# A change to a kernel

A Trainium2 kernel in raw Bass. Each change is traced through the code before it is run; then its result is given, and at the end why.

## The inputs

From the reference program:

~~~python
kernel_name = 'mk_xattn_ffn_d1_seqx_r4_ed9e60'
~~~

The reference program's inputs, by name, type and shape:

~~~text
x: float32 [2, 1024, 256]
ctx_1024: float32 [2, 154, 256]
L0_xattn_Wq: float32 [16, 256, 16]
L0_xattn_bq: float32 [16, 16]
L0_xattn_Wk: float32 [16, 256, 16]
L0_xattn_bk: float32 [16, 16]
L0_xattn_Wv: float32 [16, 256, 16]
L0_xattn_bv: float32 [16, 16]
L0_xattn_Wo: float32 [256, 256]
L0_xattn_bo: float32 [256]
L0_ffn_router_w: float32 [8, 256]
L0_ffn_w1: float32 [8, 1024, 256]
L0_ffn_w2: float32 [8, 256, 1024]
~~~

## The kernel

This version passes the check below. Parts that the changes do not touch are left out, as marked.

~~~python
import math
import numpy as np
import concourse.bass as bass
from concourse import mybir
from contextlib import ExitStack, nullcontext
B, S, D = 2, 1024, 256
KEYS = 154
HEADS, DK = 16, 16
E, HID = 8, 1024
TOK = B * S
P = 128
TILES = TOK // P
KC = D // P
REM = KEYS - P
GH = P // DK
GROUPS = HEADS // GH
QUADS = HEADS // 4
PAIRED = HEADS // 2
MACROS = TILES // 2
PAIR = 2 * P
PAIRS = (2 * TOK + E * (PAIR - 1)) // PAIR
SLOTS = 2 * PAIRS
ROW = D + 2
PICKS = 2 * TILES
HJ = HID // P
W1, W2 = KC * HID, HJ * D
WB = W1 + W2
# ... lines 28 to 34 stand in the diff
    rows = nc.dram_tensor("rows", [TOK + P, ROW], fp32).ap()
    kd = nc.dram_tensor("kd", [B, 2, 32, PAIRED, 2 * KEYS], fp32).ap()
    qd = nc.dram_tensor("qd", [3, 2, 32, PAIRED, PAIR], fp32).ap()
    md = nc.dram_tensor("md", [3, 4 * PAIRED, PAIR], fp32).ap()
    with ExitStack() as ctx:
        def sb(name, shape, dt=fp32):
            return ctx.enter_context(nc.sbuf_tensor(name, shape, dt))
        def sem(name):
            return ctx.enter_context(nc.semaphore(name))
        id_sb = sb("id_sb", [P, P])
        mask_sb = sb("mask_sb", [P, GH])
        before_sb = sb("before_sb", [P, P])
        before_bf = sb("before_bf", [P, P], bf16)
        ones_bf = sb("ones_bf", [P, P], bf16)
        em8_sb = sb("em8_sb", [P, E])
        count_sb = sb("count_sb", [P, P])
        tilecode_sb = sb("tilecode_sb", [P, PICKS])
        lane_sb = sb("lane_sb", [P, 1])
        wq_sb = sb("wq_sb", [P, KC, D])
        wo_sb = sb("wo_sb", [P, KC, D])
        rw_sb = sb("rw_sb", [P, KC, E])
        bq_sb = sb("bq_sb", [P, GROUPS])
        bq4_sb = sb("bq4_sb", [P, GROUPS])
        bk_sb = sb("bk_sb", [P, GROUPS])
# ... lines 59 to 72 left out
        n0 = B * PAIRED * 2 * KEYS
        KS = kb_part(0, (B, PAIRED, 2 * KEYS), "b p k", b=B, p=PAIRED)
        n1 = n0 + B * PAIRED * P
        KR = kb_part(n0, (B, PAIRED, P), "b p k", b=B, p=PAIRED)
        n2 = n1 + 3 * PAIRED * PAIR
        QS = kb_part(n1, (3, PAIRED, PAIR), "u p n", u=3, p=PAIRED)
        n3 = n2 + 2 * 2 * GROUPS * PAIR
        Q2 = kb_part(n2, (2, 2, GROUPS, PAIR), "u s g n", u=2, s=2, g=GROUPS)
        KMW = GROUPS * 2 * KEYS
        KM = [KB[:, n1 + (1 + b) * PAIRED * PAIR:n1 + (1 + b) * PAIRED * PAIR + 2 * KMW]
              .rearrange("p (s g a k) -> p s g a k", s=2, g=GROUPS, a=2) for b in range(B)]
        VP = sb("VP", [P, (B + 2) * 768 + 5 * 4 * P])
        V_all = VP[:, 0:B * VW].rearrange("p (b v) -> p b v", b=B)
        V_main = V_all[:, :, 0:HEADS * 32].rearrange("p b (h c) -> p b h c", h=HEADS)
        V_rest = V_all[:, :, HEADS * 32:VW].rearrange("p b (q c) -> p b q c", q=QUADS)
        o1 = B * VW
        OTs = VP[:, o1:o1 + QUADS * PAIR].rearrange("p (q n) -> p q n", q=QUADS)
        wraw1 = VP[:, 0:2 * W1].rearrange("p (e w) -> p e w", e=2)
        big = sb("big", [P, 2 * (HEADS * KEYS + HEADS * P)])
        PTm = big[:, 0:HEADS * PAIR].rearrange("p (h n) -> p h n", h=HEADS)
        PTr = big[:, HEADS * PAIR:(HEADS + QUADS) * PAIR].rearrange("p (q n) -> p q n", q=QUADS)
        ctx_sb = big[:, 0:KC * B * KEYS].rearrange("p (c n) -> p c n", c=KC)
        wk_sb = big[:, 1024:1024 + KC * D].rearrange("p (c n) -> p c n", c=KC)
        wv_sb = big[:, 2048:2048 + KC * D].rearrange("p (c n) -> p c n", c=KC)
# ... lines 97 to 102 stand in the diff
        xnT = sb("xnT", [P, KC, PAIR])
        qf = sb("qf", [P, GROUPS, PAIR])
        mx = sb("mx", [P, 2, 2, PAIRED])
        nm = sb("nm", [P, 2, 2, 2, PAIRED], f32r)
        nmT = sb("nmT", [4 * PAIRED, PAIR])
        rec = sb("rec", [P, 2, HEADS])
        heads = sb("heads", [P, 2, HEADS, DK])
        OT = sb("OT", [P, GROUPS, PAIR])
        xb = sb("xb", [P, 2, D])
        x1 = sb("x1", [P, 2, 2, D])
        st2 = sb("st2", [P, 2, 2, 6])
        mv2 = sb("mv2", [P, 2, 2, 4])
        xn2 = sb("xn2", [P, 2, 2, D])
        xn2T = sb("xn2T", [P, KC, PAIR])
        zero = sb("zero", [P, ROW])
        wts = sb("wts", [P, TILES, 2])
        r_a, r_b, r_o1, r_o2, r_ex = (sb(n, [P, TILES, E]) for n in ("r_a", "r_b", "r_o1", "r_o2", "r_ex"))
        r_m1 = sb("r_m1", [P, TILES])
        r_m2 = sb("r_m2", [P, TILES])
        r_c = sb("r_c", [P, TILES])
        r_e2 = sb("r_e2", [P, TILES])
        r_s = sb("r_s", [P, TILES])
# ... lines 125 to 151 left out
        t_new = sb("t_new", [1, PAIRS + 1])
        t_used = sb("t_used", [1, 1], i32)
        t_split = sb("t_split", [1, PAIRS], i32)
        XG = big[:, WB:WB + 4 * ROW].rearrange("p (u c) -> p u c", u=4)
        xgT = sb("xgT", [P, 2, 2, KC, PAIR], f32r)
        wrow = sb("wrow", [P, 4, 2, 4])
        gtok = sb("gtok", [P, 4], i32)
        rowtok = sb("rowtok", [P, 4, 2], i32)
        o5 = WB + 4 * ROW
        hid = big[:, o5:o5 + HID * 2].rearrange("p (b n) -> p b n", b=4)
        HTb = sb("HTb", [P, HT], f32r)
        hidT = [part.rearrange("p (s j n) -> p s j n", s=2, j=HJ)
                for part in (HTb[:, :], KB[:, 2 * W1 + 4 * W2:2 * W1 + 4 * W2 + HT])]
        o6 = o5 + HID * 2
        ys = big[:, o6:o6 + 4 * D].rearrange("p (u d) -> p u d", u=4)
        y_low = big[:, o6 + 4 * D:o6 + 6 * D].rearrange("p (h d) -> p h d", h=2)
        ps_s = [ctx.enter_context(nc.psum_tensor(f"ps_s{u}", [P, 2, 512], fp32)) for u in range(2)]
        ps_t = [ctx.enter_context(nc.psum_tensor(f"ps_t{u}", [P, 512], fp32)) for u in range(2)]
        ps_a = ctx.enter_context(nc.psum_tensor("ps_a", [P, 512], fp32))
        ps_c = ctx.enter_context(nc.psum_tensor("ps_c", [P, 512], fp32))
        ps_v = [ps_t[1], ps_t[0]]
        ld_k, ld_v, ld_q, ld_w, ld_c, ld_xa, ld_xb, ld_x0, ld_x1 = (sem(n) for n in
# ... lines 174 to 180 stand in the diff
        ks_loaded = [sem(f"ks_loaded{b}") for b in range(B)]
        v_psum, v_made = sem("v_psum"), sem("v_made")
        st1_made, mv1_made, var1_made, rstd1_made = (sem(n) for n in ("st1_made", "mv1_made", "var1_made", "rstd1_made"))
        xn_made, xnT_psum, xnT_made = sem("xn_made"), sem("xnT_psum"), sem("xnT_made")
        q_psum, qf_made, q_hi_made, q_lo_made = sem("q_psum"), sem("qf_made"), sem("q_hi_made"), sem("q_lo_made")
        qd_stored = [sem(f"qd_stored{u}") for u in range(3)]
        md_stored = [sem(f"md_stored{u}") for u in range(3)]
        qs_loaded = [sem(f"qs_loaded{u}") for u in range(3)]
        nm_loaded = [sem(f"nm_loaded{u}") for u in range(3)]
        s_psum, mx_made, nm_hi, nm_made, nmT_psum, nmT_made = (sem(n) for n in
            ("s_psum", "mx_made", "nm_hi", "nm_made", "nmT_psum", "nmT_made"))
        g_psum, p_made, pv_psum, o_made = sem("g_psum"), sem("p_made"), sem("pv_psum"), sem("o_made")
        bT_psum, rec_made, heads_made, hT_psum, OT_made = (sem(n) for n in
            ("bT_psum", "rec_made", "heads_made", "hT_psum", "OT_made"))
        xb_made, wo_psum, x1_made = sem("xb_made"), sem("wo_psum"), sem("x1_made")
        x1_stored = [sem(f"x1_stored{u}") for u in range(2)]
        xr_stored = [sem(f"xr_stored{u}") for u in range(2)]
        st2_made, mv2_made, var2_made, rstd2_made, xn2_made = (sem(n) for n in ("st2_made", "mv2_made", "var2_made", "rstd2_made", "xn2_made"))
        xn2T_psum, xn2T_made, lg_psum, lg_made = (sem(n) for n in ("xn2T_psum", "xn2T_made", "lg_psum", "lg_made"))
        r_step, r_shift, r_exp, pick_made, rank_psum = (sem(n) for n in ("r_step", "r_shift", "r_exp", "pick_made", "rank_psum"))
        at_slot_made, at_lane_made, coded_made, codes_psum = (sem(n) for n in
            ("at_slot_made", "at_lane_made", "coded_made", "codes_psum"))
        lane_made, code_made, pairs_made = sem("lane_made"), sem("code_made"), sem("pairs_made")
        w1_loaded, w1_hi, w1_lo = sem("w1_loaded"), sem("w1_hi"), sem("w1_lo")
        w2_loaded, w2_hi, w2_lo = sem("w2_loaded"), sem("w2_hi"), sem("w2_lo")
        xg_loaded = [sem(f"xg_loaded{u}") for u in range(2)]
        xgT_psum, xgT_made, gtok_made, wr1, wrow_made = (sem(n) for n in
            ("xgT_psum", "xgT_made", "gtok_made", "wr1", "wrow_made"))
        up_psum, hid_made, hidT_lo, xgT_hi = (sem(n) for n in
            ("up_psum", "hid_made", "hidT_lo", "xgT_hi"))
        down_psum, low_made, ys_made, added = sem("down_psum"), sem("low_made"), sem("ys_made"), sem("added")
        dve_passed, pool_passed = sem("dve_passed"), sem("pool_passed")
# ... lines 213 to 244 left out
        def _(sp):
            sp.dma_start(ctx_sb, ctxT.rearrange("(c p) n -> p c n", p=P)).then_inc(ld_k, 16)
            sp.dma_start(wk_sb, wk.rearrange("(c p) n -> p c n", p=P)).then_inc(ld_k, 16)
            sp.dma_start(bk_sb[:, :], bk.rearrange("(g p) -> p g", p=P),
                         allow_slow_non_contiguous=True).then_inc(ld_k, 16)
            sp.dma_start(mask_sb[:, :], headmask).then_inc(ld_k, 16)
            sp.dma_start(wv_sb, wv.rearrange("(c p) n -> p c n", p=P)).then_inc(ld_v, 16)
            sp.dma_start(bv_sb[:, :], bv.unsqueeze(0).to_broadcast([P, D])).then_inc(ld_v, 16)
            sp.dma_start(before_sb[:, :], before).then_inc(ld_c, 16)
            sp.dma_start(em8_sb[:, :], em8).then_inc(ld_c, 16)
            sp.dma_start(count_sb[:, :], count).then_inc(ld_c, 16)
            sp.dma_start(tilecode_sb[:, :], tilecode).then_inc(ld_c, 16)
            sp.dma_start(lane_sb[:, :], lane).then_inc(ld_c, 16)
# ... lines 258 to 302 left out
                    sp.wait_ge(w2_lo, e - 1)
                if e:
                    sp.wait_ge(w2_loaded, 16 * e)
                sp.dma_start(wraw2[:, e % 2, :], wexp[e, :, W1:WB]).then_inc(w2_loaded, 16)
            load_expert(0)
            sp.wait_ge(wts_made, 1)
            sp.dma_start(rows[0:TOK, D:D + 2].rearrange("(t p) c -> p t c", p=P), wts[:, :, :],
                         allow_slow_non_contiguous=True).then_inc(wts_stored, 16)
            load_expert(1)
            for u in range(2):
                sp.wait_ge(xg_loaded[u], 32)
            for e in range(2, E):
                load_expert(e)
        @block.gpsimd
        def _(pool):
            pool.memset(ones_bf[:, :], 1.0).then_inc(const_made, 1)
            pool.memset(half_sb[:, :], -0.5).then_inc(const_made, 1)
            pool.memset(zero[:, :], 0.0).then_inc(zero_made, 1)
            pool.memset(V_all[:, :, :], 0.0).then_inc(v_zeroed, 1)
            pool.wait_ge(zero_made, 1)
            pool.tensor_copy(KR[:, :, :, :].rearrange("z b p k -> z (b p k)").rearrange("z (n k) -> z n k", k=2 * P),
                             zero[:, 0:2 * P].unsqueeze(1).to_broadcast([P, B * PAIRED // 2, 2 * P])).then_inc(kr_zeroed, 1)
# ... lines 325 to 332 stand in the diff
                    pool.sem_inc(pool_passed, 1)
            def rstd(m, stats, made, rstd_made):
                pool.wait_ge(made, m + 1)
                pool.tensor_tensor(stats[:, m % 2, :, 3], stats[:, m % 2, :, 2],
                                   half_sb[:, 0:1].to_broadcast([P, 2]), ALU.pow).then_inc(rstd_made, 1)
            def norm1(m):
                u = m % 2
                pool.wait_ge(rstd1_made, m + 1)
                if m >= 2:
                    pool.wait_ge(xnT_psum, m - 1)
                for i in range(2):
                    pool.tensor_scalar(xn[:, u, i, :], xs[:, 2 * m + i, :], mv1[:, u, i, 0:1], mv1[:, u, i, 3:4],
                                       ALU.subtract, ALU.mult).then_inc(xn_made, 1)
            def norm2(m):
                u = m % 2
                rstd(m, mv2, var2_made, rstd2_made)
                pool.wait_ge(rstd2_made, m + 1)
                if m >= 2:
                    pool.wait_ge(xr_stored[u], 16 * (m // 2))
                    pool.wait_ge(xn2T_psum, m - 1)
                for i in range(2):
                    pool.tensor_scalar(xn2[:, u, i, :], x1[:, u, i, :], mv2[:, u, i, 0:1], mv2[:, u, i, 3:4],
# ... lines 355 to 362 left out
            def residual(m):
                if m >= 1:
                    pool.wait_ge(x1_made, 2 * m)
                pool.tensor_tensor(xb[:, :, :], xs[:, 2 * m:2 * m + 2, :],
                                   bo_sb[:, :].unsqueeze(1).to_broadcast([P, 2, D]), ALU.add).then_inc(xb_made, 1)
            def keys_read(b):
                pool.wait_ge(kd_stored[b], 64)
                pool.dma_start(KS[0:32, b, :, :], kd[b, 0, :, :, :]).then_inc(ks_loaded[b], 16)
                pool.dma_start(KS[32:96, b, :, :], kd[b, :, :, :, :].rearrange("s l p k -> (s l) p k")).then_inc(ks_loaded[b], 16)
            def queries_read(m):
                u = m % 3
                pool.wait_ge(qd_stored[u], 64 * (m // 3 + 1))
                if m >= 3:
                    pool.wait_ge(g_psum, 10 * (m - 2))
                if m in (1, 2):
                    pool.wait_ge(kd_stored[m - 1], 64)
                pool.dma_start(QS[0:64, u, :, :], qd[u, :, :, :, :].rearrange("s l p n -> (s l) p n")).then_inc(qs_loaded[u], 16)
                pool.dma_start(QS[64:96, u, :, :], qd[u, 0, :, :, :]).then_inc(qs_loaded[u], 16)
            def maxima_read(m):
                u = m % 3
                pool.wait_ge(md_stored[u], 16 * (m // 3 + 1))
                if m >= 3:
                    pool.wait_ge(g_psum, 10 * (m - 2))
                pool.dma_start(QS[96:100, u, :, :], md[u, :, :].rearrange("(r q) n -> r q n", q=PAIRED)).then_inc(nm_loaded[u], 16)
            for m in range(2):
                rstd(m, mv1, var1_made, rstd1_made)
# ... lines 389 to 394 stand in the diff
                if has(0):
                    maxima_read(m)
                if has(2):
                    queries_read(m + 2)
                if has(3):
                    low_queries(m + 3)
                if m == -3:
                    keys_read(1)
                if m >= -2 and has(4):
                    rstd(m + 4, mv1, var1_made, rstd1_made)
                    norm1(m + 4)
                if has(0):
                    if m == 0:
                        pool.wait_ge(ld_w, 48)
                    residual(m)
            steps(step)
            pool.wait_ge(ld_c, 80)
            pool.tensor_scalar(lane_1[:, 0:1], lane_sb[:, :], float(TOK + 1), None, ALU.add).then_inc(lane_made, 1)
            pool.tensor_scalar(lane_1[:, 1:2], lane_sb[:, :], -1.0, -float(3 * TOK + 1), ALU.mult, ALU.add).then_inc(lane_made, 1)
            pool.wait_ge(lane_made, 2)
            for k in range(2):
                picks = slice(k * TILES, (k + 1) * TILES)
                pool.tensor_scalar(pick_code[:, picks], tilecode_sb[:, picks], float(P) * (1 - 2 * k),
                                   lane_1[:, k:k + 1], ALU.mult, ALU.add).then_inc(code_made, 1)
# ... lines 419 to 439 left out
            def pair(s, u, i, has):
# ... lines 441 to 445 left out
                for h in range(2):
# ... lines 447 to 449 left out
                    pool.indirect_dma_start(out, bass.IndirectOffsetOnAxis(rowtok[:, u, h:h + 1], 0),
                                            ys[:, 2 * (u % 2) + h, :], None, compute_op=ALU.add).then_inc(added, 16)
# ... lines 452 to 458 left out
        def _(act):
# ... lines 460 to 464 left out
            act.dma_start(id_sb[:, :], ident).then_inc(ld_q, 16)
            act.dma_start(wq_sb[:, :, :], wq.rearrange("(c p) n -> p c n", p=P)).then_inc(ld_q, 16)
            to_cols(bq, bq_sb[:, :]).then_inc(ld_q, 16)
            act.dma_start(xs[:, 2:4, :], xv[:, 2:4, :]).then_inc(ld_x0, 16)
            act.dma_start(bo_sb[:, :], bo.unsqueeze(0).to_broadcast([P, D])).then_inc(ld_w, 16)
# ... lines 470 to 472 left out
            act.wait_ge(ld_q, 48)
            act.mul(bq4_sb[:, :], bq_sb[:, :], DK ** -0.5).then_inc(bq_made, 1)
# ... lines 475 to 480 left out
            def evac_q(m):
# ... lines 482 to 484 left out
                for g in range(GROUPS):
                    last = act.activation(qf[:, g, :], ps_c[:, g * PAIR:(g + 1) * PAIR], ACT.Identity,
                                          bias=bq4_sb[:, g:g + 1], scale=DK ** -0.5)
                last.then_inc(qf_made, 1)
# ... lines 489 to 492 left out
            def evac_maxima(m):
# ... lines 494 to 496 left out
                act.activation(nmT[:, :], ps_c[0:4 * PAIRED, 0:PAIR], ACT.Copy).then_inc(nmT_made, 1)
            def exp(m, j):
# ... lines 499 to 501 left out
                dst = PTr[:, 2 * j:2 * j + 2, :] if j < 2 else PTm[:, 2 * (j - 2):2 * (j - 2) + 2, :]
                act.activation(dst, ps_t[(j + 1) % 2][:, :].rearrange("p (h n) -> p h n", h=2), ACT.Exp).then_inc(p_made, 1)
# ... lines 504 to 509 left out
            def evac_heads(m):
# ... lines 511 to 513 left out
                act.activation(OT[:, :, :], ps_a[:, :].rearrange("p (g n) -> p g n", g=GROUPS), ACT.Copy).then_inc(OT_made, 1)
# ... lines 515 to 554 left out
            def split_w2(e, par):
                act.wait_ge(w2_loaded, 16 * e + 16)
                dst = ws2[:, par, 0, :] if isinstance(par, int) else ws2[:, bass.ds(par, 1), 0, :].squeeze(1)
                act.activation(dst, raw(wraw2, e, slice(0, W2)), ACT.Copy).then_inc(w2_hi, 1)
# ... lines 559 to 603 left out
        def _(dve):
# ... lines 605 to 607 left out
                    dve.sem_inc(dve_passed, 1)
            def x_tile(t):
                return xs[:, t, :] if isinstance(t, int) else xs[:, bass.ds(t, 1), :].squeeze(1)
            def statistics1(m):
                u = m % 2
                if m >= 2:
                    dve.wait_ge(xn_made, 2 * (m - 1))
                for i in range(2):
                    if m == 0:
                        dve.wait_ge((ld_xa, ld_xb)[i], 16)
                    dve.bn_stats(st1[:, u, i, :], xs[:, 2 * m + i, :]).then_inc(st1_made, 1)
                for i in range(2):
                    dve.wait_ge(st1_made, 2 * m + i + 1)
                    dve.bn_aggr(mv1[:, u, i, 0:2], st1[:, u, i, :]).then_inc(mv1_made, 1)
                dve.wait_ge(mv1_made, 2 * m + 2)
                dve.tensor_scalar(mv1[:, u, :, 2], mv1[:, u, :, 1], EPS, None, ALU.add).then_inc(var1_made, 1)
            statistics1(0)
            dve.wait_ge(ld_k, 64)
            dve.tensor_reduce(mask2[:, :], mask_sb[:, :].rearrange("p (r a) -> p a r", a=2), AX.X, ALU.add).then_inc(mask_made, 1)
            dve.wait_ge(k_psum, 1)
            for g in range(GROUPS):
                dve.tensor_scalar(KT[:, g, :], ps_s[0][:, g, 0:B * KEYS], bk_sb[:, g:g + 1], None,
# ... lines 630 to 635 stand in the diff
                    dve.tensor_scalar(KM[b][:, 0, :, a, :], src, mask2[:, a:a + 1], None, ALU.mult).then_inc(km_hi, 1)
                for a in range(2):
                    dve.wait_ge(km_hi, 2 * b + a + 1)
                    dve.scalar_tensor_tensor(KM[b][:, 1, :, a, :], src, mask2[:, a:a + 1],
# ... lines 640 to 650 stand in the diff
            masked_keys(1)
            def values(b):
                dve.wait_ge(v_psum, b + 1)
                bank = ps_v[b]
                dve.tensor_tensor(V_main[:, b, :, 0:DK], bank[:, 0:D].rearrange("p (h c) -> p h c", h=HEADS),
                                  bv_sb[:, :].rearrange("p (h c) -> p h c", h=HEADS), ALU.add).then_inc(v_made, 1)
                for j in range(4):
                    lanes = slice(32 * j, 32 * j + REM)
                    rest = bank[lanes, D:2 * D].rearrange("p (q j c) -> p q j c", j=4, c=DK)
                    bvr = bv_sb[lanes, :].rearrange("p (q j c) -> p q j c", j=4, c=DK)
                    dve.tensor_tensor(V_rest[lanes, b, :, 32 * j:32 * j + DK], rest[:, :, j, :], bvr[:, :, j, :],
                                      ALU.add).then_inc(v_made, 1)
            dve.wait_ge(ld_v, 32)
            dve.wait_ge(v_zeroed, 2)
            for j in range(4):
                dve.memset(V_rest[32 * j:32 * j + REM, :, :, 32 * j + DK:32 * j + DK + 1], 1.0).then_inc(v_made, 1)
            for b in range(B):
                values(b)
# ... lines 669 to 675 stand in the diff
                dve.wait_ge(s_psum, 8 * m + n + 1)
                dve.tensor_reduce(mx[:, i, :, 2 * k:2 * k + 2].rearrange("p a b -> p b a"),
                                  ps_s[n % 2][:, :, 0:2 * KEYS].rearrange("p b (h k) -> p b h k", h=2),
                                  AX.X, ALU.max).then_inc(mx_made, 1)
            def negatives(m):
                src = mx[:, :, :, :].rearrange("p i a q -> p (i a) q")
                hi, lo = (nm[:, :, :, s, :].rearrange("p i a q -> p (i a) q") for s in range(2))
                dve.wait_ge(mx_made, 8 * m + 8)
                if m >= 1:
                    dve.wait_ge(nmT_psum, m)
                dve.tensor_scalar(hi, src, -1.0, None, ALU.mult).then_inc(nm_hi, 1)
                dve.wait_ge(nm_hi, m + 1)
                dve.scalar_tensor_tensor(lo, src, -1.0, hi.bitcast(fp32),
                                         ALU.mult, ALU.subtract).then_inc(nm_made, 1)
            def normalise(m, i):
                dve.wait_ge(bT_psum, 2 * m + i + 1)
                turned = (ps_a, ps_c)[i][:, :].rearrange("p (h c) -> p h c", h=HEADS)
                dve.reciprocal(rec[:, i, :], turned[:, :, DK]).then_inc(rec_made, 1)
                dve.wait_ge(rec_made, 2 * m + i + 1)
                if m >= 1:
                    dve.wait_ge(hT_psum, m)
                dve.tensor_tensor(heads[:, i, :, :], turned[:, :, 0:DK],
                                  rec[:, i, :].unsqueeze(2).to_broadcast([P, HEADS, DK]), ALU.mult).then_inc(heads_made, 1)
            def add_residual(m, i):
# ... lines 700 to 705 left out
                dve.tensor_tensor(x1[:, u, i, :], (ps_a, ps_c)[i][:, 0:D], xb[:, i, :], ALU.add).then_inc(x1_made, 1)
            def statistics2(m):
# ... lines 708 to 715 left out
                dve.tensor_scalar(mv2[:, u, :, 2], mv2[:, u, :, 1], EPS, None, ALU.add).then_inc(var2_made, 1)
# ... lines 717 to 748 left out
            bc_t = lambda a: a.unsqueeze(2).to_broadcast(wide)
            bc_e = lambda a: a.unsqueeze(1).to_broadcast(wide)
# ... lines 751 to 753 left out
            def top(src, m, o):
                then(dve.tensor_reduce(m, src, AX.X, ALU.max))
                then(dve.tensor_tensor(r_b[:, :, :], src, bc_t(m), ALU.is_ge))
                then(dve.tensor_tensor(r_b[:, :, :], r_b[:, :, :], bc_e(em8_sb[:, :]), ALU.mult))
                then(dve.tensor_reduce(r_c[:, :], r_b[:, :, :], AX.X, ALU.min))
                then(dve.tensor_tensor(o, bc_e(em8_sb[:, :]), bc_t(r_c[:, :]), ALU.is_equal))
            def first_tables():
                wide = [1, PAIRS + 1, E]
                then(dve.tensor_tensor(t_cmp[:, :, :], count_sb[0:1, 0:PAIRS + 1].unsqueeze(2).to_broadcast(wide),
                                       r_st[0:1, :].unsqueeze(1).to_broadcast(wide), ALU.is_ge))
                then(dve.tensor_reduce(t_e[:, :], t_cmp[:, :, :], AX.X, ALU.add))
                then(dve.scalar_tensor_tensor(t_sum[:, :], t_e[:, 1:PAIRS + 1], float(E), t_e[:, 0:PAIRS],
                                              ALU.mult, ALU.add))
                then(dve.tensor_scalar(t_pair[:, :], t_sum[:, :], -float(E + 1), None, ALU.add))
                then(dve.memset(t_new[:, 0:1], 0.0))
                then(dve.tensor_tensor(t_sum[:, :], t_e[:, 1:PAIRS + 1], t_e[:, 0:PAIRS], ALU.subtract))
                then(dve.scalar_tensor_tensor(t_new[:, 1:PAIRS + 1], t_e[:, 1:PAIRS + 1], -1.0, t_sum[:, :],
                                              ALU.add, ALU.mult))
                then(dve.scalar_tensor_tensor(t_split[:, :], t_new[:, 0:PAIRS], float(E), t_new[:, 1:PAIRS + 1],
                                              ALU.mult, ALU.add))
            top(LG[:, :, :], r_m1[:, :], r_o1[:, :, :])
            dve.tensor_tensor(r_a[:, :, :], LG[:, :, :], bc_t(r_m1[:, :]), ALU.subtract).then_inc(r_shift, 1)
            then(dve.scalar_tensor_tensor(r_rank[:, 0:TILES, :], r_o1[:, :, :], -3e38, LG[:, :, :], ALU.mult, ALU.add))
# ... lines 777 to 779 left out
            dve.tensor_tensor(r_pick[:, 0:TILES, :], r_o1[:, :, :], r_o2[:, :, :], ALU.add).then_inc(pick_made, 1)
            dve.wait_ge(r_exp, 2)
            then(dve.tensor_reduce(r_c[:, :], r_ex[:, :, :], AX.X, ALU.add))
# ... lines 783 to 786 left out
            then(dve.tensor_scalar(r_i[:, :], r_rank[:, TILES, :], float(PAIR - 1), None, ALU.add))
# ... lines 788 to 791 left out
            for n, d in enumerate((1, 2, 4)):
                then(dve.tensor_tensor(r_p[:, 1 - n % 2, 4:4 + E], r_p[:, n % 2, 4:4 + E],
                                       r_p[:, n % 2, 4 - d:4 + E - d], ALU.add))
            then(dve.tensor_tensor(r_st[:, :], r_p[:, 1, 4:4 + E], r_n[:, :], ALU.subtract))
            then(dve.tensor_scalar(r_base[:, :], r_st[:, :], float(PAIR), None, ALU.mult))
            then(dve.tensor_tensor(r_a[:, :, :], r_rank[:, 0:TILES, :], bc_e(r_base[:, :]), ALU.add))
            for k, o in ((0, r_o1), (1, r_o2)):
                then(dve.tensor_tensor(r_b[:, :, :], r_a[:, :, :], o[:, :, :], ALU.mult))
                then(dve.tensor_reduce(r_pos[:, k, :], r_b[:, :, :], AX.X, ALU.add))
# ... lines 801 to 803 left out
            dve.tensor_tensor(at_slot[:, :, :], count_sb[:, 0:SLOTS].unsqueeze(1).to_broadcast([P, PICKS, SLOTS]),
                              slot_f[:, :].unsqueeze(2).to_broadcast([P, PICKS, SLOTS]),
# ... lines 806 to 808 left out
            dve.tensor_tensor(coded[:, :, :], at_slot[:, :, :],
                              pick_code[:, :].unsqueeze(2).to_broadcast([P, PICKS, SLOTS]),
                              ALU.mult).then_inc(coded_made, 1)
            then(dve.scalar_tensor_tensor(lane_f[:, :], slot_f[:, :], -float(P),
                                          r_pos[:, :, :].rearrange("p k t -> p (k t)"), ALU.mult, ALU.add))
            for k in range(4):
                picks = slice(8 * k, 8 * k + 8)
                dve.tensor_tensor(at_lane[:, picks, :], count_sb[:, :].unsqueeze(1).to_broadcast([P, 8, P]),
                                  lane_f[:, picks].unsqueeze(2).to_broadcast([P, 8, P]),
# ... lines 818 to 838 left out
            dve.scalar_tensor_tensor(gtok[:, :], t_a[:, 0:4], -1.0, t_b[:, 0:4], ALU.add, ALU.add).then_inc(gtok_made, 1)
            then(dve.scalar_tensor_tensor(tok_i[:, :], t_a[:, :], -1.0, t_b[:, :], ALU.add, ALU.add))
# ... lines 841 to 847 left out
            def take_rows(s, u, more):
# ... lines 849 to 866 left out
                dve.tensor_tensor(wrow[:, u, :, 3], wrow[:, u, :, 0], wrow[:, u, :, 1], ALU.add).then_inc(wrow_made, 1)
# ... lines 868 to 882 left out
            def pair(s, u, i, has):
# ... lines 884 to 893 left out
                for h in range(2):
# ... lines 895 to 897 left out
                    dve.scalar_tensor_tensor(ys[:, 2 * (u % 2) + h, :], ps_t[h][:, 0:D], wrow[:, u, h, 3:4],
                                             y_low[:, h, :], ALU.mult, ALU.add).then_inc(ys_made, 1)
# ... lines 900 to 905 left out
        def _(pe):
            mm = pe.matmul
            def keep_busy(n):
                for _ in range(n):
                    mm(ps_t[0][:, :].rearrange("p (a n) -> p a n", a=4), ones_bf[:, :],
                       ones_bf[:, :].unsqueeze(1).to_broadcast([P, 4, P]), start=True, stop=True)
            pe.wait_ge(const_made, 2)
            keep_busy(12)
            def xn_transposes(m):
                pe.wait_ge(xn_made, 2 * m + 2)
# ... lines 916 to 921 left out
                for i in range(2):
                    for c in range(KC):
                        last = pe.transpose(ps_c[:, c * PAIR + i * P:c * PAIR + (i + 1) * P],
                                            xn[:, m % 2, i, c * P:(c + 1) * P], id_sb[:, :])
                last.then_inc(xnT_psum, 1)
            def q_product(m):
                pe.wait_ge(xnT_made, m + 1)
                for g in range(GROUPS):
                    for c in range(KC):
                        last = mm(ps_c[:, g * PAIR:(g + 1) * PAIR], wq_sb[:, c, g * P:(g + 1) * P],
                                  xnT[:, c, :], start=c == 0, stop=c == KC - 1)
                last.then_inc(q_psum, 1)
            pe.wait_ge(ld_k, 64)
            for g in range(GROUPS):
                for c in range(KC):
                    last = mm(ps_s[0][:, g, 0:B * KEYS], wk_sb[:, c, g * P:(g + 1) * P], ctx_sb[:, c, :],
                              start=c == 0, stop=c == KC - 1)
            last.then_inc(k_psum, 1)
            pe.wait_ge(ld_q, 48)
            def value_product(b):
                for c in range(KC):
                    mm(ps_v[b][:, 0:D], ctx_sb[:, c, b * KEYS:b * KEYS + P], wv_sb[:, c, :],
                       start=c == 0, stop=c == KC - 1)
                for c in range(KC):
                    for j in range(4):
                        last = mm(ps_v[b][32 * j:32 * j + REM, D:2 * D],
                                  ctx_sb[:, c, b * KEYS + P:(b + 1) * KEYS], wv_sb[:, c, :],
                                  start=c == 0, stop=c == KC - 1)
                last.then_inc(v_psum, 1)
            def scores(m, n):
                i, k, u = n // 4, n % 4, m % 3
                if n == 0:
                    pe.wait_ge(qs_loaded[u], 32 * (m // 3 + 1))
                    if m == 0:
                        pe.wait_ge(ks_loaded[0], 32)
                        pe.wait_ge(k_made, 2)
                    if m == MACROS // B:
                        pe.wait_ge(ks_loaded[1], 32)
                if 8 * m + n >= 2:
                    pe.wait_ge(mx_made, 8 * m + n - 1)
                for j in range(2):
                    p = 2 * k + j
                    last = mm(ps_s[n % 2][:, j, 0:2 * KEYS], QS[0:96, u, p, i * P:(i + 1) * P],
                              KS[0:96, m // (MACROS // B), p, :], start=True, stop=True)
                last.then_inc(s_psum, 1)
            def maxima_transposes(m):
                pe.wait_ge(nm_made, m + 1)
                if m >= 2:
                    pe.wait_ge(x1_made, 2 * (m - 1))
                elif m == 1:
                    pe.wait_ge(qf_made, 4)
                else:
                    pe.wait_ge(qf_made, 3)
                for i in range(2):
# ... lines 976 to 988 stand in the diff
                        pe.wait_ge(p_made, 10 * m - 1)
                elif j == 1:
                    if m >= 2:
                        pe.wait_ge(lg_made, m - 1)
                    if m >= 1:
                        pe.wait_ge(p_made, 10 * m)
                else:
                    pe.wait_ge(p_made, 10 * m + j - 1)
# ... lines 997 to 1006 stand in the diff
                b = m // (MACROS // B)
                bank = (ps_a, ps_c)[n][:, :].rearrange("p (q n) -> p q n", q=2)
                pe.wait_ge(p_made, 10 * m + (6 if n == 0 else 10))
                if n == 0 and m >= 1:
                    pe.wait_ge(x1_made, 2 * m - 1)
                if n == 1:
                    pe.wait_ge(nmT_made, min(m + 2, MACROS))
                    if m == MACROS - 1:
                        pe.wait_ge(x1_made, 2 * m)
                for k in range(2):
                    q = 2 * n + k
                    mm(bank[:, k, :], V_rest[:, b, q, :], PTr[:, q, :], start=True, stop=True, skip_group_check=True)
                    for j in range(4):
                        last = mm(bank[32 * j:32 * j + 32, k, :], V_main[:, b, 4 * q + j, :], PTm[:, 4 * q + j, :],
                                  start=False, stop=True, skip_group_check=True)
                last.then_inc(pv_psum, 1)
            def back_transposes(m, i):
                pe.wait_ge(o_made, 2 * m + 2)
                for q in range(QUADS):
                    last = pe.transpose((ps_a, ps_c)[i][:, q * P:(q + 1) * P], OTs[:, q, i * P:(i + 1) * P], id_sb[:, :])
                last.then_inc(bT_psum, 1)
            def head_transposes(m):
                pe.wait_ge(heads_made, 2 * m + 2)
                for i in range(2):
                    for g in range(GROUPS):
                        last = pe.transpose(ps_a[:, g * PAIR + i * P:g * PAIR + (i + 1) * P],
                                            heads[:, i, g * GH:(g + 1) * GH, :].rearrange("p h c -> p (h c)"), id_sb[:, :])
                last.then_inc(hT_psum, 1)
            def wo_product(m, i):
# ... lines 1036 to 1038 left out
                for g in range(GROUPS):
                    last = mm((ps_a, ps_c)[i][:, 0:D], OT[:, g, i * P:(i + 1) * P], wo_sb[:, g, :],
                              start=g == 0, stop=g == GROUPS - 1)
                last.then_inc(wo_psum, 1)
            def xn2_transposes(m):
                pe.wait_ge(xn2_made, 2 * m + 2)
                pe.wait_ge(p_made, min(10 * (m + 2), 10 * MACROS))
                for i in range(2):
                    for c in range(KC):
                        last = pe.transpose(ps_t[0][:, c * PAIR + i * P:c * PAIR + (i + 1) * P],
                                            xn2[:, m % 2, i, c * P:(c + 1) * P], id_sb[:, :])
                last.then_inc(xn2T_psum, 1)
            def router(m):
                pe.wait_ge(xn2T_made, m + 1)
                for i in range(2):
                    for c in range(KC):
                        last = mm(ps_t[0][:, i * E:(i + 1) * E], xn2T[:, c, i * P:(i + 1) * P], rw_sb[:, c, :],
                                  start=c == 0, stop=c == KC - 1)
                last.then_inc(lg_psum, 1)
            def step(m, has):
                if m == -2:
                    pe.wait_ge(ld_v, 32)
                    for b in range(B):
# ... lines 1062 to 1123 left out
            mm(cols, before_bf[:, :], r_pick[:, :, :], start=True, stop=True)
            for t in range(TILES):
                last = mm(cols[:, t + 1:TILES + 1, :], ones_bf[:, :],
                          r_pick[:, t:t + 1, :].to_broadcast([P, TILES - t, E]),
                          start=False, stop=True, skip_group_check=True)
            last.then_inc(rank_psum, 1)
            pe.wait_ge(coded_made, 1)
            for n in range(PICKS):
                if n % 8 == 0:
                    pe.wait_ge(at_lane_made, n // 8 + 1)
                last = mm(ps_a[:, 0:SLOTS], at_lane[:, n, :], coded[:, n, :], start=n == 0, stop=n == PICKS - 1)
            last.then_inc(codes_psum, 1)
            def row_transposes(s, u):
# ... lines 1137 to 1139 left out
                for h in range(2):
                    for c in range(KC):
                        last = pe.transpose(ps_c[:, c * PAIR + h * P:c * PAIR + (h + 1) * P],
                                            XG[:, 2 * (u % 2) + h, c * P:(c + 1) * P], id_sb[:, :])
                last.then_inc(xgT_psum, 1)
# ... lines 1145 to 1147 left out
            def up(s, u, e, h):
                if h == 0:
                    pe.wait_ge(xgT_made, s + 1)
                for j in range(4 * h, 4 * h + 4):
# ... lines 1152 to 1155 left out
                    for k in range(KC):
                        for n, (a, w) in enumerate(PARTS):
                            last = mm(ps_s[j // 4][:, j // 2 % 2, (j % 2) * PAIR:(j % 2 + 1) * PAIR],
                                      w1[:, w, k, j * P:(j + 1) * P], xgT[:, u % 2, a, k, :],
                                      start=k == 0 and n == 0, stop=k == KC - 1 and n == 2)
                    if j % 2:
                        last.then_inc(up_psum, 1)
            def down(s, u, e):
                par = e % 2
                pe.wait_ge(w2_lo, e + 1)
                for h in range(2):
# ... lines 1167 to 1169 left out
                    for j in range(HJ):
                        if h == 0 and j % 2 == 0:
                            pe.wait_ge(hidT_lo, 4 * s + j // 2 + 1)
                        mm(ps_t[h][:, :].rearrange("p (w d) -> p w d", w=2), hidT[u % 2][:, 0, j, half_rows],
                           w2[:, bass.ds(par, 1), :, j, :].squeeze(1), start=j == 0, stop=j == HJ - 1,
                           skip_group_check=True)
                        last = mm(ps_t[h][:, 0:D], hidT[u % 2][:, 1, j, half_rows],
                                  w2[:, bass.ds(par, 1), 0, j, :].squeeze(1), start=False, stop=j == HJ - 1,
                                  skip_group_check=True)
                    last.then_inc(down_psum, 1)
            keep_busy(20)
            row_transposes(0, 0)
            pe.wait_ge(pairs_made, 1)
            read_used(pe)
            up(0, 0, 0, 0)
            row_transposes(1, 1)
            up(0, 0, 0, 1)
            def pair(s, u, i, has):
                both = pe.value_load(table(t_pair, s), min_val=0, max_val=E * E - 1)
                e0, e1 = both % E, both // E
                if has(1):
                    with if_used(pe, s + 1):
                        up(s + 1, (u + 1) % 4, e1, 0)
                        if has(2):
                            with if_used(pe, s + 2):
                                row_transposes(s + 2, (u + 2) % 4)
                        up(s + 1, (u + 1) % 4, e1, 1)
                down(s, u, e0)
            ff_pairs(pe, pair)
def kernel(x, ctx_1024, L0_xattn_Wq, L0_xattn_bq, L0_xattn_Wk, L0_xattn_bk, L0_xattn_Wv, L0_xattn_bv,
           L0_xattn_Wo, L0_xattn_bo, L0_ffn_router_w, L0_ffn_w1, L0_ffn_w2):
    import concourse.bacc as _bacc
    from concourse.bass_utils import run_bass_kernel_spmd as _run
    def laid(a, *order):
# ... lines 1204 to 1219 stand in the diff
        "bo": laid(L0_xattn_bo),
        "rwT": laid(L0_ffn_router_w, 1, 0),
# ... lines 1222 to 1228 stand in the diff
        "tilecode": np.broadcast_to(np.arange(TILES)[None] - TILES * np.array([[1], [3]]), (P, 2, TILES))
                      .reshape(P, PICKS).astype(np.float32),
        "lane": lanes[:, None].astype(np.float32),
    }
    nc = _bacc.Bacc("TRN2", target_bir_lowering=False, num_devices=1)
    arrays, args = {}, []
    for name, a in data.items():
        arrays[f"in_{name}"] = np.ascontiguousarray(a)
        args.append(nc.dram_tensor(f"in_{name}", a.shape, mybir.dt.from_np(a.dtype), kind="ExternalInput").ap())
    args.append(nc.dram_tensor("result", [TOK + P, D], mybir.dt.float32, kind="ExternalOutput").ap())
    xattn_moe_kernel(nc, *args)
    r = _run(nc, [arrays], core_ids=[0])
    return r.results[0]["result"][0:TOK].reshape(B, S, D)
~~~

## The check

Each version is built for the chip and then run in the instruction-level simulator with its race detector on. The run must end, and the outputs must be finite and agree with the reference within bounds. A version can fail by a data race, a semaphore race, a deadlock, NaN or inf, wrong values, a read of memory that it has not written, or a refusal by the build. The simulator fills memory that was never written with NaN and refuses most reads of bytes that still belong to an earlier tile.

## Change 1, to the kernel above

~~~diff
--- before.py
+++ after.py
@@ -28,7 +28,7 @@
 VW = HEADS * 32 + QUADS * P
 EPS = 1e-5
 def xattn_moe_kernel(nc, x, ctxT, wq, bq, wk, bk, wv, bv, wo, bo, rwT, wexp,
-                     ident, headmask, own, before, em8, count, tilecode, lane, out):
+                     ident, headmask, before, em8, count, tilecode, lane, out):
     fp32, f32r = mybir.dt.float32, mybir.dt.float32r
     bf16, fp16, i32 = mybir.dt.bfloat16, mybir.dt.float16, mybir.dt.int32
     ALU, ACT, AX = mybir.AluOpType, mybir.ActivationFunctionType, mybir.AxisListType
@@ -97,6 +97,7 @@
         KT = big[:, 3072:3072 + GROUPS * B * KEYS].rearrange("p (g n) -> p g n", g=GROUPS)
         wraw2 = big[:, 0:2 * W2].rearrange("p (e w) -> p e w", e=2)
         mask2 = sb("mask2", [P, 2])
+        own = sb("own", [P, 2])
         st1 = sb("st1", [P, 2, 2, 6])
         mv1 = sb("mv1", [P, 2, 2, 4])
         xn = sb("xn", [P, 2, 2, D])
@@ -174,7 +175,7 @@
             ("ld_k", "ld_v", "ld_q", "ld_w", "ld_c", "ld_xa", "ld_xb", "ld_x0", "ld_x1"))
         zero_made, zero_stored, wts_made, wts_stored = (sem(n) for n in ("zero_made", "zero_stored", "wts_made", "wts_stored"))
         const_made, v_zeroed, kr_zeroed = (sem(n) for n in ("const_made", "v_zeroed", "kr_zeroed"))
-        ones_loaded = sem("ones_loaded")
+        own_made, ones_made = sem("own_made"), sem("ones_made")
         bq_made, mask_made = sem("bq_made"), sem("mask_made")
         k_psum, k_made, km_hi, km_lo, kr_made = (sem(n) for n in ("k_psum", "k_made", "km_hi", "km_lo", "kr_made"))
         kd_stored = [sem(f"kd_stored{b}") for b in range(B)]
@@ -325,8 +326,6 @@
             pool.wait_ge(v_zeroed, 1)
             pool.memset(V_main[:, :, :, DK:DK + 1], 1.0).then_inc(v_zeroed, 1)
             pool.wait_ge(const_made, 2)
-            pool.dma_start(KS[96:100, :, :, :].rearrange("r b p k -> r (b p) k"),
-                           own.unsqueeze(1).to_broadcast([4, B * PAIRED, 2 * KEYS])).then_inc(ones_loaded, 16)
             def wait_alone(s, n):
                 pool.wait_ge(s, n)
                 if not isinstance(n, int):
@@ -389,6 +388,14 @@
                 norm1(m)
                 if m == 0:
                     keys_read(0)
+            pool.wait_ge(own_made, 1)
+            pool.wait_ge(xn_made, 4)
+            for a in range(2):
+                if a:
+                    pool.wait_ge(ones_made, 1)
+                pool.tensor_copy(KS[96:100, :, :, a * KEYS:(a + 1) * KEYS].rearrange("r b p k -> r (b p) k"),
+                                 own[96:100, a:a + 1].unsqueeze(2).to_broadcast([4, B * PAIRED, KEYS])).then_inc(ones_made, 1)
+            pool.wait_ge(ones_made, 2)
             def step(m, has):
                 if has(-2):
                     norm2(m - 2)
@@ -630,6 +637,9 @@
                                   ALU.add).then_inc(k_made, 1)
             dve.wait_ge(mask_made, 1)
             dve.wait_ge(k_made, 2)
+            dve.wait_ge(ld_q, 48)
+            dve.tensor_reduce(own[96:100, :], id_sb[96:100, 96:100].rearrange("p (a r) -> p a r", a=2), AX.X,
+                              ALU.add).then_inc(own_made, 1)
             def masked_keys(b):
                 src = KT[:, :, b * KEYS:(b + 1) * KEYS]
                 for a in range(2):
@@ -640,11 +650,12 @@
                                              KM[b][:, 0, :, a, :].bitcast(fp32), ALU.mult, ALU.subtract).then_inc(km_lo, 1)
             def last_keys(b):
                 dve.wait_ge(ks_loaded[b], 32)
-                dst = KR[0:100, b, :, :].rearrange("p (q e) (j k) -> p e q j k", e=2, k=32)
-                src = KS[0:100, b, :, :].rearrange("p (q e) (a k) -> p e q a k", e=2, a=2)
-                for e in range(2):
-                    dve.tensor_copy(dst[:, e, :, 2 * e:2 * e + 2, 0:REM],
-                                    src[:, e, :, :, P:KEYS].bitcast(fp32)).then_inc(kr_made, 1)
+                dst = KR[0:100, b, :, :].rearrange("p (g r e) (j k) -> p g e r j k", g=2, e=2, k=32)
+                src = KS[0:100, b, :, :].rearrange("p (r e g) (a k) -> p g e r a k", g=2, e=2, a=2)
+                for g in range(GROUPS):
+                    for e in range(2):
+                        dve.tensor_copy(dst[:, g, e, :, 2 * e:2 * e + 2, 0:REM],
+                                        src[:, g, e, :, :, P:KEYS].bitcast(fp32)).then_inc(kr_made, 1)
             masked_keys(0)
             dve.wait_ge(ld_x0, 16)
             statistics1(1)
@@ -669,7 +680,7 @@
             dve.wait_ge(ld_x1, 16)
             statistics1(2)
             dve.wait_ge(kr_zeroed, 1)
-            dve.wait_ge(ones_loaded, 16)
+            dve.wait_ge(ones_made, 2)
             last_keys(0)
             def maxima(m, n):
                 i, k = n // 4, n % 4
@@ -976,13 +987,15 @@
                     last = pe.transpose(ps_c[0:4 * PAIRED, i * P:(i + 1) * P],
                                         nm[:, i, :, :, :].rearrange("p a s q -> p (a s q)").bitcast(fp32), id_sb[:, :])
                 last.then_inc(nmT_psum, 1)
+            def place(p):
+                return 2 * (p % 4) + p // 4
             def turned_scores(m, j):
                 u, b = m % 3, m // (MACROS // B)
                 bank = ps_t[(j + 1) % 2][:, :].rearrange("p (h n) -> p h n", h=2)
                 if j == 0:
                     pe.wait_ge(nm_loaded[u], 16 * (m // 3 + 1))
                     if m % (MACROS // B) == 0:
-                        pe.wait_ge(kr_made, 2 * b + 2)
+                        pe.wait_ge(kr_made, 4 * b + 4)
                     if m == 0:
                         pe.wait_ge(v_made, 4 + 5 * B)
                     if m >= 1:
@@ -997,10 +1010,11 @@
                 for h in range(2):
                     if j < 2:
                         for p in (4 * j + 2 * h, 4 * j + 2 * h + 1):
-                            last = mm(bank[:, h, :], KR[0:100, b, p, :], QS[0:100, u, p, :],
+                            last = mm(bank[:, h, :], KR[0:100, b, p, :], QS[0:100, u, place(p), :],
                                       start=p % 2 == 0, stop=p % 2 == 1)
                     else:
-                        last = mm(bank[:, h, :], KS[0:100, b, j - 2, h * KEYS:h * KEYS + P], QS[0:100, u, j - 2, :],
+                        last = mm(bank[:, h, :], KS[0:100, b, place(j - 2), h * KEYS:h * KEYS + P],
+                                  QS[0:100, u, place(j - 2), :],
                                   start=True, stop=True)
                 last.then_inc(g_psum, 1)
             def value_sums(m, n):
@@ -1204,16 +1218,14 @@
         return np.ascontiguousarray(np.asarray(a).transpose(*order)) if order else np.asarray(a)
     w1 = laid(L0_ffn_w1, 0, 2, 1).reshape(E, KC, P, HID).transpose(0, 2, 1, 3).reshape(E, P, KC * HID)
     w2 = laid(L0_ffn_w2, 0, 2, 1).reshape(E, HJ, P, D).transpose(0, 2, 1, 3).reshape(E, P, HJ * D)
-    def by_pairs(a):
-        return np.ascontiguousarray(a.reshape(-1, 4, GROUPS, 2 * DK).transpose(0, 2, 1, 3)).reshape(-1, D)
     lanes = np.arange(P)
     data = {
         "x": laid(x).reshape(TOK, D),
         "ctxT": laid(ctx_1024, 2, 0, 1).reshape(D, B * KEYS),
-        "wq": by_pairs(laid(L0_xattn_Wq, 1, 0, 2)),
-        "bq": by_pairs(laid(L0_xattn_bq)).reshape(D),
-        "wk": by_pairs(laid(L0_xattn_Wk, 1, 0, 2)),
-        "bk": by_pairs(laid(L0_xattn_bk)).reshape(D),
+        "wq": laid(L0_xattn_Wq, 1, 0, 2).reshape(D, D),
+        "bq": laid(L0_xattn_bq).reshape(D),
+        "wk": laid(L0_xattn_Wk, 1, 0, 2).reshape(D, D),
+        "bk": laid(L0_xattn_bk).reshape(D),
         "wv": laid(L0_xattn_Wv, 1, 0, 2).reshape(D, D),
         "bv": laid(L0_xattn_bv).reshape(D),
         "wo": laid(L0_xattn_Wo),
@@ -1222,7 +1234,6 @@
         "wexp": np.concatenate([w1, w2], axis=2),
         "ident": np.eye(P, dtype=np.float32),
         "headmask": (lanes[:, None] // DK == np.arange(GH)[None]).astype(np.float32),
-        "own": np.repeat(np.eye(2, dtype=np.float32), 2, axis=0).repeat(KEYS, axis=1),
         "before": (lanes[:, None] < lanes[None]).astype(np.float32),
         "em8": np.broadcast_to(np.arange(E) - float(E), (P, E)).astype(np.float32),
         "count": np.broadcast_to(np.arange(P), (P, P)).astype(np.float32),
~~~

### Trace

1. The hunks, in order.
   - Signature: DRAM input `own` goes.
   - `own = sb("own", [P, 2])`: a new fp32 SBUF tensor, 8 bytes a partition.
   - Semaphores: `ones_loaded` out, `own_made` and `ones_made` in.
   - Pool: the DMA into `KS[96:100]` goes.
   - Pool, after the two prologue trips: waits on `own_made` and `xn_made`, two `tensor_copy` into `KS[96:100]`.
   - DVE: wait `ld_q`, then a `tensor_reduce` of `id_sb` into `own`.
   - `last_keys`: four copies per batch with new index orders.
   - DVE: `ones_loaded` 16 becomes `ones_made` 2.
   - PE: `place(p)`, `kr_made` threshold 4b+4, `KS`/`QS` indexed through `place`.
   - Host: `by_pairs` and the `own` array go; `wq`, `bq`, `wk`, `bk` stay in natural order.

2. Arguments. The `args` list follows `data`. After `ident`, `headmask` it now gives `before, em8, count, tilecode, lane`, and the signature drops `own` at the same place. `laid(L0_xattn_bq).reshape(D)` gives 256 values and the weights reshape to [256, 256], the shapes that `by_pairs` returned. The inputs line up.

3. Values in `own`. The source is `id_sb[96:100, 96:100]`, viewed `p (a r) -> p a r` with a=2, so partition 96+i, entry a sums columns 96+2a and 97+2a. Rows 96, 97 give [1, 0]; rows 98, 99 give [0, 1]. The removed array was `np.repeat(eye(2), 2, axis=0).repeat(KEYS, axis=1)`: rows 0, 1 one in columns 0..153, rows 2, 3 one in 154..307. The maxima rows are laid `(a s q)`, with r = 2a+s, so each half receives both its high and low parts. The bytes match.

4. Is `id_sb` present at the reduce? ACT issues `id_sb`, `wq_sb` and `bq` on `ld_q`, 3 × 16 = 48, and DVE waits 48, the full sum. The Trainium skill (DMA page) says that the full increment means all data landed. The output is fp32 in SBUF on partitions 96..99, legal for VectorE, with a free-axis reduction and no low-precision accumulation.

5. Pool copies. `KS[96:100, :, :, a*KEYS:(a+1)*KEYS]` merges b and p: stride 308 for p, 8 × 308 for b, so 16 regular steps and shape [4, 16, 154]. The source [4, 1] becomes [4, 1, 1], broadcast to [4, 16, 154]. Both operands are in SBUF, which GpSimd may touch. The f32r destination receives an engine copy from fp32, so values are produced in the destination's dtype; 0 and 1 are exact. `own_made` >= 1 covers the cross-engine read of `own`.

6. Do the two copies cover all of rows 96..99? a=0 writes 0..153 and a=1 writes 154..307, over 16 (b, p) slots. That is the old DMA's extent. `keys_read` writes partitions 0..95 only, so it shares no byte with them. The scores matmuls read only 0..95.

7. Who reads rows 96..99 and after what? DVE `last_keys(0)` reads `KS[0:100]` after `ones_made` >= 2. The second copy is issued after `ones_made` >= 1, so 2 means both copies are complete. PE's `turned_scores` reads `KS[0:100]` and first waits `kr_made` at m=0, whose increments follow the DVE wait. The Pool-to-PE ordering is therefore transitive through DVE, for both batches, since both batches' rows are filled before `ones_made` is 2. No unordered access remains there.

8. Deadlock on `own_made`? Pool's prologue m=0 needs `var1_made` 1 from `statistics1(0)`, then `keys_read(0)` needs `kd_stored[0]` 64, whose source is `masked_keys(0)`. DVE order is `statistics1(0)`, `k_made`, wait `ld_q`, own reduce, `masked_keys(0)`, `statistics1(1)`. The reduce waits on PE's `k_psum` and on ACT's loads only; PE's early wait is `const_made` 2, already issued by Pool. So `own_made` precedes everything Pool needs in the prologue.

9. Then `pool.wait_ge(xn_made, 4)`: `norm1(0)` and `norm1(1)` give 2 each, exactly 4, and both precede the wait. DVE's `statistics1(2)` wants `xn_made` 2, met. DVE then waits `ones_made` 2 while Pool needs nothing further from DVE. No cycle closes.

10. Semaphore thresholds. `last_keys` increments 2 × 2 = 4 per batch. PE waits 4 for b=0 and 8 for b=1. All increments are from in-order DVE, and batch 1's follow batch 0's. The middle value 4 cannot be met by a batch 1 increment.

11. Layout. Old `by_pairs` read columns as (r of 4, g of 2, 32) and placed them (g, r, 32): group g, lane block r held pair 2r+g. The stores to `kd` and `qd` are left out, but the old code read slot p of `KS` and `QS` as true pair p, so the store sends (g, r) to slot 2r+g. Now group g, block r holds pair 4g+r. `place(4g+r)` = 2r+g. Samples: place(0)=0, place(1)=2, place(3)=6, place(4)=1, place(7)=7. A permutation, and it fits.

12. Biases and masks: `bq`, `bk` move with their columns through `(g p) -> p g`. `headmask` is lane // 16 and `mask2` splits even and odd sixteens within a 32-lane block, the same for either pair order.

13. Are the maxima still matched? `scores` uses slot p for both `QS` and `KS`, `mx` is stored by slot, `nm` and `md` carry slot q, and `QS[96:100]` gets slot q. `turned_scores` takes all 100 rows at `place(p)`, so data and maxima are from one slot. Consistent.

14. `last_keys` by hand. Destination pair is (g r e) = 4g+2r+e; source slot is (r e g) = 4r+2e+g, and place(4g+2r+e) = 2(2r+e)+g, equal. First trip g=0, e=0: pairs 0, 2 from slots 0, 4, lane blocks 0..1. Last trip g=1, e=1: pairs 5, 7 from slots 3, 7, blocks 2..3. Shapes are [100, 2, 2, 26] both sides. The j block 2e+a is the head modulo 4, as `V_rest` expects. All eight pairs are filled, and the remaining columns stay zero from `kr_zeroed`, still awaited.

15. PE, j < 2: j=1, h=1 takes p=6, 7, `KR` natural with `QS` slots 5, 7, one accumulation group into quad 3. For j=9, pair 7 uses slot 7 in both operands; `exp` writes heads 14, 15. At j=3, pair 1 uses slot 2, heads 2, 3. `V_main` is in natural order. Bank use is unchanged.

16. Weighing. The riskiest new access is the Pool write of `KS[96:100]` against DVE and PE reads; `dve.wait_ge(ones_made, 2)` before `last_keys(0)`, with `kr_made` 4b+4 on PE, closes it. The riskiest value change is the pair order, closed by `place` matching 2r+g. SBUF growth is 8 bytes plus padding. No fault was found on the printed lines; the forecast is that the version ends with correct values.

Verdict before the run: it passes the check (chance of passing: 91 in 100).

### Result

The version passed the check. It also gave the right result on a Trainium2 chip.

## Why change 1 passed

A near version failed with a data race:

~~~text
RaceCondition: Serialization hazard (Pool instruction with Q7 core 6 reading SBUF partitions 96-111 then Pool instruction with Q7 core 0 reading SBUF partitions 96-111): the earlier instruction is Pool instruction #19 and engine Pool is only synchronized with Pool instructions through #17 when the current instruction issues; two Q7 cores both reading, or both writing, the same 16 SBUF partitions at the same time can corrupt data and hang the Pool engine (seen on trn2 hardware). Make the Pool engine wait for the earlier instruction's completion before it issues the current one.
Earlier instruction:
[cut]
~~~

From that version to this one:

~~~diff
--- before.py
+++ after.py
@@ -390,7 +390,11 @@
                     keys_read(0)
             pool.wait_ge(own_made, 1)
+            pool.wait_ge(xn_made, 4)
             for a in range(2):
+                if a:
+                    pool.wait_ge(ones_made, 1)
                 pool.tensor_copy(KS[96:100, :, :, a * KEYS:(a + 1) * KEYS].rearrange("r b p k -> r (b p) k"),
                                  own[96:100, a:a + 1].unsqueeze(2).to_broadcast([4, B * PAIRED, KEYS])).then_inc(ones_made, 1)
+            pool.wait_ge(ones_made, 2)
             def step(m, has):
                 if has(-2):
~~~

The place most easily broken is on the Pool queue. The new `tensor_copy` pair starts at partition 96, so Q7 core 0 serves 96 to 111. The preceding `norm1(1)` instructions start at partition 0, so core 6 serves those partitions.

The message supplies the rule: two cores both reading, or both writing, the same 16 partitions at once can corrupt data and hang Pool. The Trainium skill (GPSIMD page) adds that consecutive Pool instructions are no barrier between cores. It states staleness across cores; the read-read hazard comes from the message.

`pool.wait_ge(xn_made, 4)` closes it, since `norm1(0)` and `norm1(1)` give 2 + 2 increments. The near version had only `pool.wait_ge(own_made, 1)`, a DVE semaphore. Its Pool was synchronized through #17 while #19 was outstanding; #19 is likely the last `tensor_scalar` of `norm1(1)`, and the second party the first copy, reading `own[96:100]`.

`pool.wait_ge(ones_made, 2)` guards the reverse meeting with the full-partition instructions of `step`. That meeting was not run on its own. Both copies start at 96 and use core 0, so the message does not show that `pool.wait_ge(ones_made, 1)` is needed.

The trace in hindsight. The forecast was right, but the deciding Pool hazard was never raised. Steps 7 and 11 to 15 carried the verdict. Step 9 counted `xn_made` 4 correctly, yet only as a deadlock question. Step 16 named the DVE and PE readers as the riskiest.

Step 8, "waits on PE's k_psum and on ACT's loads only": false, DVE also passes `ld_k` 64. Step 8, "`own_made` precedes everything Pool needs": false, `var1_made` 1 comes from `statistics1(0)`, before the reduce.

Step 11 inferred the left-out stores; the correct output supports that slot mapping.

To carry over. When a Pool compute instruction starting at a nonzero partition is placed among full-partition Pool instructions, count the Q7 cores from each operand's start. Look for completion waits before and after it wherever different cores read, or write, the same 16 partitions.
